# A change to a kernel

A Trainium2 kernel in raw Bass. Each change is traced through the code before it is run; then its result is given, and at the end why.

## The inputs

From the reference program:

~~~python
kernel_name = 'mk_prb_d1_jaxref_r4_e77f19'
_drawn_inputs = setup_inputs
def setup_inputs(seed: int=0):
    np.random.seed(seed)
    _w = jnp.asarray
    def _L0_attn_setup():
        import jax, jax.numpy as jnp
        import numpy as np
        EMBED_DIM = 256
        NUM_HEADS = 16
        HEAD_DIM = EMBED_DIM // NUM_HEADS
        B, T = (2, 512)
        key = jax.random.key(seed)
        kx, kqkv, kout = jax.random.split(key, 3)
        x = jax.random.normal(kx, (B, T, EMBED_DIM), dtype=jnp.float32)
        bound = 1.0 / np.sqrt(EMBED_DIM)
        w_qkv = jax.random.uniform(kqkv, (EMBED_DIM, 3 * EMBED_DIM), dtype=jnp.float32, minval=-bound, maxval=bound)
        w_out = jax.random.uniform(kout, (EMBED_DIM, EMBED_DIM), dtype=jnp.float32, minval=-bound, maxval=bound)
        return {'x': x, 'w_qkv': w_qkv, 'w_out': w_out}
    _L0_attn_in = _L0_attn_setup()
    def _L0_ffn_setup():
        import jax, jax.numpy as jnp
        import numpy as np
        B, T, D, R, E = (32, 256, 256, 64, 8)
        key = jax.random.key(seed)
        ks = jax.random.split(key, 12)
        inp = {}
        inp['x'] = jax.random.normal(ks[0], (B, T, D), dtype=jnp.float32)
        inp['base_W'] = jax.random.normal(ks[1], (D, D), dtype=jnp.float32) * (1.0 / np.sqrt(D))
        inp['base_b'] = jax.random.normal(ks[2], (D,), dtype=jnp.float32) * 0.01
        inp['disc_mu'] = jax.random.normal(ks[3], (E, D), dtype=jnp.float32) * 0.5
        inp['disc_sigma'] = jax.random.uniform(ks[4], (E, D), dtype=jnp.float32, minval=0.5, maxval=1.5)
        inp['down_W'] = jax.random.normal(ks[5], (E, D, R), dtype=jnp.float32) * (1.0 / np.sqrt(D))
        inp['down_b'] = jax.random.normal(ks[6], (E, R), dtype=jnp.float32) * 0.01
        inp['up_W'] = jax.random.normal(ks[7], (E, R, D), dtype=jnp.float32) * (1.0 / np.sqrt(R))
        inp['up_b'] = jax.random.normal(ks[8], (E, D), dtype=jnp.float32) * 0.01
        inp['conv_W'] = jax.random.normal(ks[9], (E, D, D), dtype=jnp.float32) * 0.02
        inp['conv_b'] = jax.random.normal(ks[10], (E, D), dtype=jnp.float32) * 0.01
        return inp
    _L0_ffn_in = _L0_ffn_setup()
    _d = {'L0_attn_x': _L0_attn_in['x'], 'L0_attn_w_qkv': _L0_attn_in['w_qkv'], 'L0_attn_w_out': _L0_attn_in['w_out'], 'L0_ffn_base_W': _L0_ffn_in['base_W'], 'L0_ffn_base_b': _L0_ffn_in['base_b'], 'L0_ffn_disc_mu': _L0_ffn_in['disc_mu'], 'L0_ffn_disc_sigma': _L0_ffn_in['disc_sigma'], 'L0_ffn_down_W': _L0_ffn_in['down_W'], 'L0_ffn_down_b': _L0_ffn_in['down_b'], 'L0_ffn_up_W': _L0_ffn_in['up_W'], 'L0_ffn_up_b': _L0_ffn_in['up_b'], 'L0_ffn_conv_W': _L0_ffn_in['conv_W'], 'L0_ffn_conv_b': _L0_ffn_in['conv_b']}
    _x0 = _d['L0_attn_x']
    _d['L0_attn_x'] = jax.random.normal(jax.random.fold_in(jax.random.key(seed), 1), (1, 4096, 256), dtype=_x0.dtype)
    del _x0
    return _d
def setup_inputs(seed=0):
    import zlib
    import numpy as np
    out = dict(_drawn_inputs(seed))
    spreads = {}
    factors = {'L0_attn_w_qkv': 4.749,
     'L0_attn_w_out': 4.699,
     'L0_ffn_base_b': 31.832,
     'L0_ffn_down_b': 177.226,
     'L0_ffn_up_b': 64.0,
     'L0_ffn_conv_b': 33.527}
    for name, (base, spread) in spreads.items():
        noise = np.random.default_rng([zlib.crc32(name.encode()), seed]).standard_normal(out[name].shape)
        drawn = base * np.exp(spread * noise) if base else spread * noise
        out[name] = jnp.asarray(drawn.astype(out[name].dtype))
    for name, factor in factors.items():
        out[name] = (out[name] * factor).astype(out[name].dtype)
    return out
~~~

## The kernel

This version passes the check below. Parts that the changes do not touch are left out, as marked.

~~~python
import concourse.bass as bass
from concourse import mybir
from contextlib import ExitStack
F32 = mybir.dt.float32
F16 = mybir.dt.float16
BF16 = mybir.dt.bfloat16
U32 = mybir.dt.uint32
ACT = mybir.ActivationFunctionType
ALU = mybir.AluOpType
AX = mybir.AxisListType
T = 4096
C = 256
HEADS = 16
D = C // HEADS
E = 8
R = 64
P = 128
CH = 512
NCH = T // CH
NT = CH // P
J = 4
NG = HEADS // J
NP = NG // 2
EPS = 1e-5
NEG = -3.0e38
SCALE = 0.25
DMA = 16
Q_PARTS = (0, 0, 1)
K_PARTS = (0, 1, 0)
SK = D * len(Q_PARTS)
SM = SK + 2
HALF = 64
HI = 2.0 ** 14
BOUND = 2.0 ** 9
EXPONENT = 0x7F800000
VW = D + 1
ORDER = [(qc, g) for qc in range(NCH) for g in (0, 1)] + [(qc, g) for qc in range(NCH - 1, -1, -1) for g in (2, 3)]
N_ITEMS = len(ORDER)
N_PAIRS = N_ITEMS // 2
STEPS = [NT * (qc + 1) for qc, _ in ORDER]
START = [sum(STEPS[:n]) for n in range(N_ITEMS + 1)]
N_STEPS = START[-1]
LEAD = 4
Q_SLOTS = 8
Q_LOAD = DMA * 6
Q_USE = Q_LOAD + DMA * 4
def pair_chunk(p):
    return ORDER[2 * p][0]
def plan():
    early = []
    at = [[] for _ in range(N_STEPS + 1)]
    for m, (qc, g) in enumerate(ORDER):
        units = [(m, kc, t, r) for kc in [*range(qc), None] for t in range(NT) for r in range(2)]
        first = START[m - 1] - LEAD if m else -LEAD - STEPS[0]
        steps = (START[m] - LEAD) - first
        for k, u in enumerate(units):
            s = first + k * steps // len(units)
            (early if s < 0 else at[s]).append(u)
    for p in range(N_PAIRS // 2, N_PAIRS):
        n = 2 * p + 3
        for t in range(NT):
            at[START[n] + t if n < N_ITEMS else N_STEPS].append((None, p, t, None))
    return early, at
EARLY, AT = plan()
UNITS = EARLY + [u for units in AT for u in units]
LAST_UNIT = {m: max(k for k, u in enumerate(UNITS) if u[0] == m) for m in range(N_ITEMS)}
OUT_UNIT = {(u[1], u[2]): k for k, u in enumerate(UNITS) if u[0] is None}
def wait(eng, sem, value):
    if value > 0:
        eng.wait_ge(sem, value)
class Kept:
    def __init__(self, nc, ctx):
        def sb(name, shape, dt=F32):
            return ctx.enter_context(nc.sbuf_tensor(name, shape, dt))
# ... lines 75 to 79 left out
        self.mask = sb("mask", [P, P], BF16)
        self.cexp = sb("cexp", [P, 1])
        self.k_in = [ctx.enter_context(nc.semaphore(f"k_in{c}")) for c in range(NCH)]
        self.q_in = [ctx.enter_context(nc.semaphore(f"q_in{s}")) for s in range(Q_SLOTS)]
        self.sel_in = ctx.enter_context(nc.semaphore("sel_in"))
        self.const_in = ctx.enter_context(nc.semaphore("const_in"))
        self.rest_out = [ctx.enter_context(nc.semaphore(f"rest_out{n}")) for n in range(2)]
def load_k(sp, kept, parts_d, c):
    for par in range(2):
        for r, part in enumerate(K_PARTS):
            src = parts_d[(2 + part) * C:(3 + part) * C, c * CH:(c + 1) * CH]
            row = par * HALF + r * D
            sp.dma_start(kept.k_st[row:row + D, :, c * CH:(c + 1) * CH],
                         src.rearrange("(h two d) t -> two d h t", two=2, d=D)[par]).then_inc(kept.k_in[c], DMA)
def load_selectors(sp, kept, io):
    for par in range(2):
        row = par * HALF + SK
        sp.dma_start(kept.k_st[row:row + 2, :, :].rearrange("p h t -> p (h t)"), io["selectors"])\
          .then_inc(kept.sel_in, DMA)
def load_q(sp, kept, parts_d, n):
    qc, g = ORDER[n]
    slot = n % Q_SLOTS
    for par in range(2):
        for r, part in enumerate(Q_PARTS):
            src = parts_d[part * C + g * J * D:part * C + (g + 1) * J * D, qc * CH:(qc + 1) * CH]
            row = par * HALF + r * D
            sp.dma_start(kept.q_st[row:row + D, slot, :, :],
                         src.rearrange("(h two d) t -> two d h t", two=2, d=D)[par]).then_inc(kept.q_in[slot], DMA)
def layernorm_projections(nc, io, scratch, kept):
    parts_d, rest_d = scratch
    with ExitStack() as ctx:
        def sb(name, shape, dt=F32):
            return ctx.enter_context(nc.sbuf_tensor(name, shape, dt))
        def sem(name):
            return ctx.enter_context(nc.semaphore(name))
# ... lines 115 to 144 left out
        sq = sb("sq", [P, 2, E])
# ... lines 146 to 155 left out
        index = sb("index", [1, 8], U32)
# ... lines 157 to 165 left out
        tp = ctx.enter_context(nc.psum_tensor("tp", [P, 2, CH], F32))
        qk_ps = ctx.enter_context(nc.psum_tensor("qk_ps", [P, 2, CH], F32))
        vb_ps = ctx.enter_context(nc.psum_tensor("vb_ps", [P, 4, CH], F32))
# ... lines 169 to 271 left out
        def _(act):
            act.dma_start(wqkv[:, :, :], io["w_qkv"].rearrange("(a p) n -> p a n", p=P)).then_inc(wq_in, DMA)
            act.dma_start(ident[:, :], io["identity"]).then_inc(w_in, DMA)
            act.dma_start(wbase[:, :, :], io["base_W"].rearrange("(a p) n -> p a n", p=P)).then_inc(w_in, DMA)
            act.dma_start(muT[:, :, :], io["disc_mu"].rearrange("(a p) n -> p a n", p=P)).then_inc(w_in, DMA)
            act.dma_start(sgT[:, :, :], io["disc_sigma"].rearrange("(a p) n -> p a n", p=P)).then_inc(w_in, DMA)
            act.wait_ge(set_up, 1)
            act.dma_start(bbase[R:R + 1, :], io["base_b"]).then_inc(w_in, DMA)
            act.wait_ge(wq_in, DMA)
            for n in range(2):
                nc.scalar.activation(junk[:, :, 0:C], wqkv[:, :, n * C:(n + 1) * C], ACT.Square,
                                     accum_out=ssq[:, n:n + 1]).then_inc(ssq_ready, 1)
                act.wait_ge(ssq_ready, n + 1)
            def root(c):
                act.wait_ge(var_ready, c + 1)
                nc.scalar.activation(std[:, :], var[:, :], ACT.Sqrt).then_inc(std_ready, 1)
            def take_transposed(c):
                for h in range(2):
                    act.wait_ge(tp_ready, c * 2 + h + 1)
                    nc.scalar.activation(xnT[:, h, c * CH:(c + 1) * CH], tp[:, h, :], ACT.Copy,
                                         accum_out=sum1[:, h, c:c + 1]).then_inc(tp_copied, 1)
                    wait(act, tp_squared, c * 2 + h - 1)
                    nc.scalar.activation(junk[:, h, :], tp[:, h, :], ACT.Square,
                                         accum_out=sum2[:, h, c:c + 1]).then_inc(tp_squared, 1)
            root(0)
            act.wait_ge(total_ready, 1)
            nc.scalar.activation(norm[:, :], total[:, :], ACT.Sqrt).then_inc(norm_ready, 1)
            root(1)
            take_transposed(0)
            for c in range(NCH):
                if c + 2 < NCH:
                    root(c + 2)
                if c + 1 < NCH:
                    take_transposed(c + 1)
                for u in range(4):
                    act.wait_ge(qk_ready, c * 4 + u + 1)
                    wait(act, parts_out[u], c * DMA)
                    nc.scalar.activation(stage[:, u, 0, :], qk_ps[:, u % 2, :], ACT.Copy).then_inc(hi_ready, 1)
                for t in range(NT):
                    act.wait_ge(v_psum, c * NT + t + 1)
                    nc.scalar.activation(kept.v_sb[:, c * NT + t, :, 0:D],
                                         vb_ps[:, t % 4, 0:C].rearrange("p (h d) -> p h d", d=D),
                                         ACT.Copy).then_inc(v_staged, 1)
        @block.gpsimd
        def _(pool):
            nc.gpsimd.memset(kept.v_sb[:, :, :, D:VW], 1.0).then_inc(v_ones, 1)
        @block.vector
        def _(dve):
# ... lines 320 to 324 left out
            LN_STEPS = 7
# ... lines 326 to 377 left out
            def link(ins):
                done[0] += 1
                ins.then_inc(loss_step, 1)
                dve.wait_ge(loss_step, done[0])
# ... lines 382 to 425 left out
        def _(pe):
# ... lines 427 to 450 left out
            for c in range(NCH):
# ... lines 452 to 462 left out
                for t in range(NT):
                    wait(pe, v_staged, c * NT + t - 3)
                    at = c * CH + t * P
                    for h in range(2):
                        last = mm(vb_ps[:, t, 0:C], xnT[:, h, at:at + P], wqkv[:, h, 2 * C:3 * C],
                                  start=(h == 0), stop=(h == 1))
                    last.then_inc(v_psum, 1)
            pe.wait_ge(expert_in, DMA * 5)
            for h in range(2):
                last = mm(tp[0:R + 1, 1, 0:C], wup[:, h, :], wconv[:, h, :], start=(h == 0), stop=(h == 1))
            last.then_inc(wuc_psum, 1)
            pe.wait_ge(v_staged, NCH * NT)
            pe.wait_ge(lo_ready, NCH * 4)
            def hidden(c):
                wait(pe, h_ready, c - 1)
                for h in range(2):
                    last = mm(qk_ps[0:R, c % 2, :], wdown[:, h, :], xnT[:, h, c * CH:(c + 1) * CH],
                              start=(h == 0), stop=(h == 1))
                last.then_inc(h_psum, 1)
            hidden(0)
            pe.wait_ge(wuc_ready, 1)
            for c in range(NCH):
# ... lines 485 to 487 left out
                for t in range(NT):
                    wait(pe, ffn_added, c * NT + t - 3)
                    at = c * CH + t * P
                    for h in range(2):
                        mm(vb_ps[:, t, 0:C], xnT[:, h, at:at + P], wbase[:, h, :], start=(h == 0), stop=False)
                    mm(vb_ps[:, t, 0:C], hT[:, c % 2, t * P:(t + 1) * P], wuc[:, :],
                       start=False, stop=True).then_inc(ffn_ready, 1)
def attention(nc, io, scratch, out, kept):
    parts_d, rest_d = scratch
    with ExitStack() as ctx:
        def sb(name, shape, dt=F32):
            return ctx.enter_context(nc.sbuf_tensor(name, shape, dt))
        def sem(name):
            return ctx.enter_context(nc.semaphore(name))
        q_st, v_sb, k_in, q_in = kept.q_st, kept.v_sb, kept.k_in, kept.q_in
        w_out, ident, mask = kept.w_out, kept.ident_b, kept.mask
        on = sb("on", [P, NCH + 2, CH])
        probs = sb("probs", [P, 2, J, CH])
        o_pair = sb("o_pair", [P, CH])
        o_t = sb("o_t", [P, CH])
        l_rec = sb("l_rec", [P, CH // 32])
        rest = sb("rest", [P, 2, NT, C])
# ... lines 510 to 513 left out
        s1 = ctx.enter_context(nc.psum_tensor("s1", [P, 4, CH], F32))
        s2 = ctx.enter_context(nc.psum_tensor("s2", [P, 3, CH], F32))
        acc = ctx.enter_context(nc.psum_tensor("acc", [P, CH], F32))
        acc_clear = sem("acc_clear")
        rest_in = [sem(f"rest_in{n}") for n in range(2)]
        s1_ready = sem("s1_ready")
        s1_read = sem("s1_read")
        split_step = sem("split_step")
        m_ready = sem("m_ready")
        s2_ready = sem("s2_ready")
        exp_done = sem("exp_done")
        mask_done = sem("mask_done")
        av_done = sem("av_done")
# ... lines 527 to 531 left out
        block = ctx.enter_context(nc.Block())
        def k_at(rows, par, head_pair, at, n):
            return kept.k_st[par * HALF:par * HALF + rows, head_pair, at:at + n]
        def q_at(rows, par, n, r, at, count):
            return q_st[par * HALF:par * HALF + rows, n % Q_SLOTS, r, at:at + count]
        def on_slot(p):
            return p if p < NCH else NCH + p % 2
        def step_at(n, pos):
            qc = ORDER[n][0]
            if pos < NT:
                return qc, pos, pos * P
            return pos // NT - 1, pos % NT, 0
        @block.sync
        def _(sp):
            def load_rest(p):
                qc, slot = pair_chunk(p), p % 2
                use = (p - N_PAIRS // 2) // 2
                wait(sp, out_done[slot], use * NT * DMA)
                sp.dma_start(rest[:, slot, :, :], rest_d[qc * CH:(qc + 1) * CH, :]
                             .rearrange("(t p) n -> p t n", p=P)).then_inc(rest_in[slot], DMA)
            def store(p, t):
                at = pair_chunk(p) * CH + t * P
                sp.wait_ge(s1_read, OUT_UNIT[p, t] + 1)
                sp.dma_start(out[at:at + P, :], rest[:, p % 2, t, :]).then_inc(out_done[p % 2], DMA)
            def place_maxima(m):
                sp.wait_ge(m_ready, m + 1)
                for par in range(2):
                    for part in range(2):
                        row = par * HALF + SK + part
                        base = (part * 2 + par) * 8
                        sp.dma_start(q_st[row:row + 1, m % Q_SLOTS, :, :].rearrange("p r (t n) -> p (r t) n", t=NT),
                                     mrows[base:base + 8, m % 2, :]).then_inc(q_in[m % Q_SLOTS], DMA)
            def follow(units, k):
                for u in units:
                    if u[0] is None:
                        store(u[1], u[2])
                    elif LAST_UNIT[u[0]] == k:
                        place_maxima(u[0])
                    k += 1
                return k
            k = follow(EARLY, 0)
            for c in range(2):
                sp.wait_ge(kept.rest_out[c], DMA * NCH // 2)
            load_rest(N_PAIRS // 2)
            load_rest(N_PAIRS // 2 + 1)
            for n in range(N_ITEMS):
                for pos in range(STEPS[n]):
                    k = follow(AT[START[n] + pos], k)
                    if pos == 0 and n and n + Q_SLOTS - 1 < N_ITEMS:
                        sp.wait_ge(s2_ready, START[n] * 4)
                        load_q(sp, kept, parts_d, n + Q_SLOTS - 1)
                p = (n - 3) // 2
                if n % 2 and N_PAIRS // 2 <= p and p + 2 < N_PAIRS:
                    load_rest(p + 2)
            follow(AT[N_STEPS], k)
            for n in range(2):
                sp.wait_ge(out_done[n], N_PAIRS // 4 * NT * DMA)
        @block.tensor
        def _(pe):
            mm = nc.tensor.matmul
            def maxima(k, m, kc, t, r):
                qc, g = ORDER[m]
                slot = 2 * (k % 2)
                n = P * (t + 1) if kc is None else CH
                at = (qc if kc is None else kc) * CH
                pe.wait_ge(q_in[m % Q_SLOTS], m // Q_SLOTS * Q_USE + Q_LOAD)
                pe.wait_ge(k_in[at // CH], DMA * 6)
                wait(pe, s1_read, k - 1)
                for par in range(2):
                    last = mm(s1[:, slot + par, 0:n], q_at(SK, par, m, r, t * P, P),
                              k_at(SK, par, 2 * g + r, at, n), start=True, stop=kc is not None)
                if kc is None:
                    for par in range(2):
                        last = mm(s1[:, slot + par, n - P:n], ident[:, :], mask[:, :], start=False, stop=True)
                last.then_inc(s1_ready, 1)
            def project(k, p, t):
                slot = 2 * (k % 2)
                pe.wait_ge(on_ready, p + 1)
                wait(pe, s1_read, k - 1)
                first = pair_chunk(p)
                for i, at in enumerate((on_slot(first), on_slot(p))):
                    last = mm(s1[:, slot, 0:C], on[:, at, t * P:(t + 1) * P], w_out[:, i, :],
                              start=(i == 0), stop=(i == 1))
                last.then_inc(s1_ready, 1)
            def unit(k, u):
                if u[0] is None:
                    project(k, u[1], u[2])
                else:
                    maxima(k, *u)
            def scores(n, pos, r):
                qc, g = ORDER[n]
                kc, i, q0 = step_at(n, pos)
                e = (START[n] + pos) * J + 2 * r
                wait(pe, exp_done, e - 1)
                for par in range(2):
                    mm(s2[:, (e + par) % 3, q0:CH], k_at(SM, par, 2 * g + r, kc * CH + i * P, P),
                       q_at(SM, par, n, r, q0, CH - q0), start=True, stop=True).then_inc(s2_ready, 1)
            def weigh(n, pos, half):
                _, g = ORDER[n]
                mu = START[n] + pos
                kc, i, q0 = step_at(n, pos)
                middle = (q0 + CH) // 2
                a, b = ((q0, middle), (middle, CH))[half]
                if half == 0:
                    if pos < NT:
                        pe.wait_ge(mask_done, n * NT + pos + 1)
                    else:
                        pe.wait_ge(exp_done, (mu + 1) * J)
                    if pos == 0:
                        wait(pe, acc_read, n)
                for j in range(J):
                    last = mm(acc[32 * j:32 * j + VW, a:b], v_sb[:, kc * NT + i, g * J + j, :],
                              probs[:, mu % 2, j, a:b], start=(pos == 0 and half == 0),
                              stop=(pos == STEPS[n] - 1 and half == 1), tile_position=(0, 32 * j))
                if half:
                    last.then_inc(av_done, 1)
            pe.wait_ge(kept.const_in, DMA * 3)
            pe.wait_ge(kept.sel_in, DMA * 2)
            pe.wait_ge(acc_clear, 1)
            k = 0
            for u in EARLY:
                unit(k, u)
                k += 1
            before = None
            for n in range(N_ITEMS):
                pe.wait_ge(q_in[n % Q_SLOTS], (n // Q_SLOTS + 1) * Q_USE)
                for pos in range(STEPS[n]):
                    units = AT[START[n] + pos]
                    for r in range(2):
                        scores(n, pos, r)
                        if before:
                            weigh(*before, r)
                        for u in units[r:r + 1] if r == 0 else units[1:]:
                            unit(k, u)
                            k += 1
                    before = n, pos
            for r in range(2):
                weigh(*before, r)
            for u in AT[N_STEPS]:
                unit(k, u)
                k += 1
        @block.scalar
        def _(act):
            scale = act.alloc_register("score_scale")
            act.reg_load(scale, kept.cexp[0:1, 0:1].bitcast(U32))
            for n in range(N_ITEMS):
                for pos in range(STEPS[n]):
                    mu = START[n] + pos
                    q0 = step_at(n, pos)[2]
                    wait(act, av_done, mu - 1)
                    for j in range(J):
                        e = mu * J + j
                        act.wait_ge(s2_ready, e + 1)
                        nc.scalar.activation(probs[:, mu % 2, j, q0:CH], s2[:, e % 3, q0:CH], ACT.Exp,
                                             scale=scale).then_inc(exp_done, 1)
        @block.gpsimd
        def _(pool):
            def normalise(n):
                pool.wait_ge(l_ready, n + 1)
                wait(pool, on_ready, n // 2)
                dst = o_pair[:, :].rearrange("p (b h d) -> p b h d", h=2, d=D)[:, :, n % 2, :]
                o = o_t[:, :].rearrange("p (b c) -> p b c", c=32)[:, :, 0:D]
                nc.gpsimd.tensor_tensor(dst, o, l_rec[:, :].unsqueeze(2).broadcast_to([P, CH // 32, D]),
                                        ALU.mult).then_inc(scaled, 1)
            for n in range(N_ITEMS):
                for i in range(NT):
                    mu = START[n] + i
                    pool.wait_ge(exp_done, (mu + 1) * J)
                    sq = probs[:, mu % 2, :, i * P:(i + 1) * P]
                    nc.gpsimd.affine_select(out=sq, in_=sq, compare_op=ALU.is_ge, fill=0.0, base=0,
                                            pattern=[[0, J], [1, P]], channel_multiplier=-1)\
                        .then_inc(mask_done, 1)
                    if i == 2 and n:
                        normalise(n - 1)
            normalise(N_ITEMS - 1)
        @block.vector
        def _(dve):
            v = nc.vector
            SPLIT_STEPS = 3
            def maxima(k, m, kc, t, r):
                slot = 2 * (k % 2)
                n = P * (t + 1) if kc is None else CH
                row = ORDER[m][0] if kc is None else kc
                dst = maxes[:, row, :].rearrange("p (par c) -> p par c", par=2)[:, :, r * NT + t]
                dve.wait_ge(s1_ready, k + 1)
                v.tensor_reduce(out=dst, in_=s1[:, slot:slot + 2, 0:n], axis=AX.X, op=ALU.max).then_inc(s1_read, 1)
            def add_projection(k, p, t):
                slot = 2 * (k % 2)
                if t == 0:
                    dve.wait_ge(rest_in[p % 2], ((p - N_PAIRS // 2) // 2 + 1) * DMA)
                dve.wait_ge(s1_ready, k + 1)
                v.tensor_tensor(rest[:, p % 2, t, :], s1[:, slot, 0:C], rest[:, p % 2, t, :], ALU.add)\
                    .then_inc(s1_read, 1)
            def split_maxima(m):
                done = [0]
                def link(ins):
                    done[0] += 1
                    ins.then_inc(split_step, 1)
                    dve.wait_ge(split_step, m * SPLIT_STEPS + done[0])
                qc = ORDER[m][0]
                dve.wait_ge(s1_read, LAST_UNIT[m] + 1)
                wait(dve, m_ready, m)
                link(v.tensor_reduce(out=negmax[:, :], in_=maxes[:, 0:qc + 1, :].rearrange("p k c -> p c k"),
                                     axis=AX.X, op=ALU.max, negate=True))
                link(v.tensor_scalar(mparts[:, 0:16], negmax[:, :], 1.0 / HI, None, ALU.mult))
                link(v.scalar_tensor_tensor(mparts[:, 16:32], mparts[:, 0:16], -HI, negmax[:, :],
                                            op0=ALU.mult, op1=ALU.add))
                assert done[0] == SPLIT_STEPS
                if m >= 2:
                    dve.wait_ge(q_in[(m - 2) % Q_SLOTS], ((m - 2) // Q_SLOTS + 1) * Q_USE)
                for b in range(4):
                    last = v.transpose(mrows[:, m % 2, 32 * b:32 * b + 32], mparts[32 * b:32 * b + 32, :])
                last.then_inc(m_ready, 1)
            def take_acc(n):
                dve.wait_ge(av_done, START[n + 1])
                wait(dve, scaled, n)
                v.transpose(o_t[:, :], acc[:, :]).then_inc(acc_read, 1)
            def invert_sums(n):
                dve.wait_ge(acc_read, n + 1)
                v.reciprocal(l_rec[:, :], o_t[:, :].rearrange("p (b c) -> p b c", c=32)[:, :, D]).then_inc(l_ready, 1)
            def put_back(p):
                if p == 0:
                    for c in range(2):
                        dve.wait_ge(kept.rest_out[c], DMA * NCH // 2)
                dve.wait_ge(scaled, 2 * p + 2)
                if p >= NCH + 2:
                    dve.wait_ge(s1_ready, OUT_UNIT[p - 2, NT - 1] + 1)
                v.transpose(on[:, on_slot(p), :], o_pair[:, :]).then_inc(on_ready, 1)
            def follow(units, k):
                for u in units:
                    if u[0] is None:
                        add_projection(k, u[1], u[2])
                    else:
                        maxima(k, *u)
                        if LAST_UNIT[u[0]] == k:
                            split_maxima(u[0])
                    k += 1
                return k
            v.memset(acc[:, :], 0.0).then_inc(acc_clear, 1)
            k = follow(EARLY, 0)
            for n in range(N_ITEMS):
                for pos in range(STEPS[n]):
                    if n:
                        if pos == 1:
                            take_acc(n - 1)
                        if pos == 2:
                            invert_sums(n - 1)
                        if pos == 3 and n % 2 == 0:
                            put_back(n // 2 - 1)
                    k = follow(AT[START[n] + pos], k)
            take_acc(N_ITEMS - 1)
            invert_sums(N_ITEMS - 1)
            put_back(N_PAIRS - 1)
            follow(AT[N_STEPS], k)
def build(nc, io, out):
    parts_d = nc.dram_tensor("qk_parts", (4 * C, T), F16).ap()
    rest_d = nc.dram_tensor("rest_scratch", (T, C), F32).ap()
    scratch = (parts_d, rest_d)
    with ExitStack() as ctx:
        kept = Kept(nc, ctx)
        layernorm_projections(nc, io, scratch, kept)
        attention(nc, io, scratch, out, kept)
def kernel(**inputs):
# ... lines 795 to 798 left out
    def halves(w):
        return w.reshape(E, 2, P, -1).transpose(0, 2, 1, 3).reshape(E * P, -1)
# ... lines 801 to 805 left out
    mask = np.zeros((P, P), ml_dtypes.bfloat16)
    mask[np.triu_indices(P, 1)] = NEG
# ... lines 808 to 827 left out
    io = {k: nc.dram_tensor(f"in_{k}", v.shape, mybir.dt.from_np(v.dtype), kind="ExternalInput").ap()
          for k, v in arrays.items()}
    out = nc.dram_tensor("out_0", (T, C), F32, kind="ExternalOutput").ap()
# ... lines 831 to 834 left out
~~~

## The check

Each version is built for the chip and then run in the instruction-level simulator with its race detector on. The run must end, and the outputs must be finite and agree with the reference within bounds. A version can fail by a data race, a semaphore race, a deadlock, NaN or inf, wrong values, a read of memory that it has not written, or a refusal by the build. The simulator fills memory that was never written with NaN and refuses most reads of bytes that still belong to an earlier tile.

## Change 1, to the kernel above

~~~diff
--- before.py
+++ after.py
@@ -1,5 +1,6 @@
 import concourse.bass as bass
 from concourse import mybir
+from collections import deque
 from contextlib import ExitStack
 F32 = mybir.dt.float32
 F16 = mybir.dt.float16
@@ -40,31 +41,206 @@
 STEPS = [NT * (qc + 1) for qc, _ in ORDER]
 START = [sum(STEPS[:n]) for n in range(N_ITEMS + 1)]
 N_STEPS = START[-1]
-LEAD = 4
+PROBS = 4
 Q_SLOTS = 8
 Q_LOAD = DMA * 6
 Q_USE = Q_LOAD + DMA * 4
+SCORE_BANKS = 3
+UNIT_SLOTS = 2
+REST_SLOTS = 2
 def pair_chunk(p):
     return ORDER[2 * p][0]
-def plan():
-    early = []
-    at = [[] for _ in range(N_STEPS + 1)]
-    for m, (qc, g) in enumerate(ORDER):
-        units = [(m, kc, t, r) for kc in [*range(qc), None] for t in range(NT) for r in range(2)]
-        first = START[m - 1] - LEAD if m else -LEAD - STEPS[0]
-        steps = (START[m] - LEAD) - first
-        for k, u in enumerate(units):
-            s = first + k * steps // len(units)
-            (early if s < 0 else at[s]).append(u)
-    for p in range(N_PAIRS // 2, N_PAIRS):
-        n = 2 * p + 3
-        for t in range(NT):
-            at[START[n] + t if n < N_ITEMS else N_STEPS].append((None, p, t, None))
-    return early, at
-EARLY, AT = plan()
-UNITS = EARLY + [u for units in AT for u in units]
-LAST_UNIT = {m: max(k for k, u in enumerate(UNITS) if u[0] == m) for m in range(N_ITEMS)}
-OUT_UNIT = {(u[1], u[2]): k for k, u in enumerate(UNITS) if u[0] is None}
+def first_query(n, pos):
+    return pos * P if pos < NT else 0
+class Weights:
+    signal = 90
+    score_latency = 175
+    score_column = 0.417
+    row = 7
+    mask = 300
+    weigh_switch = 100
+    weigh_start = 130
+    exp_start, exp_column, exp_least = 100, 0.85, 220
+    max_start, max_column = 115, 1.04
+    split, rows = 1900, 3000
+    take, invert, put = 710, 250, 710
+    select, normalise = 650, 620
+    add, project = 420, 1000
+    queries, rest = 9000, 8000
+    spare = 600
+class Plan:
+    def __init__(self):
+        self.units = []
+        self.before = [[] for _ in range(2 * N_STEPS + 1)]
+        self.take_at, self.invert_at, self.put_at, self.queries_at, self.rest_at = ({} for _ in range(5))
+        self.normalise_at = {}
+        self.run()
+        self.last_unit = {u[0]: k for k, u in enumerate(self.units)}
+        self.out_unit = {(u[1], u[2]): k for k, u in enumerate(self.units) if u[0] is None}
+    def run(self):
+        W, NEVER = Weights, 1e18
+        steps = [(n, pos) for n in range(N_ITEMS) for pos in range(STEPS[n])]
+        width = [CH - first_query(n, pos) for n, pos in steps]
+        passes = deque((m, kc, t, r) for m, (qc, _) in enumerate(ORDER)
+                       for kc in [*range(qc), None] for t in range(NT) for r in range(2))
+        projections = deque()
+        to_read = {m: 2 * steps_ for m, steps_ in enumerate(STEPS)}
+        to_read[None] = 0
+        free = dict(pe=0.0, act=0.0, dve=0.0, pool=0.0)
+        made, read = [], []
+        scored, exped, selected, weighed = [], [], {}, []
+        rows, taken, queries = {}, {}, {m: 0.0 for m in range(Q_SLOTS)}
+        rested = {p: 0.0 for p in range(N_PAIRS // 2, N_PAIRS // 2 + REST_SLOTS)}
+        duties = []
+        pair = step = part = 0
+        in_row_tiles = True
+        def exp_time(s):
+            return max(W.exp_start + W.exp_column * width[s], W.exp_least)
+        def columns(u):
+            return 2 * (P * (u[2] + 1) if u[1] is None else CH)
+        def read_time(u):
+            return W.add if u[0] is None else W.max_start + W.max_column * columns(u)
+        def at(times, index):
+            if index < 0:
+                return 0.0
+            return times[index] + W.signal if index < len(times) else NEVER
+        while True:
+            now = free["pe"]
+            u, unit_at = None, NEVER
+            if projections and max(projections[0][0], rested.get(projections[0][1][1], NEVER)) <= now:
+                u = projections[0][1]
+                unit_at = max(now, at(read, len(made) - UNIT_SLOTS), rested.get(u[1], NEVER))
+            elif passes:
+                u = passes[0]
+                unit_at = max(now, at(read, len(made) - UNIT_SLOTS), queries.get(u[0], NEVER))
+            elif projections:
+                u = projections[0][1]
+                unit_at = max(now, projections[0][0], at(read, len(made) - UNIT_SLOTS), rested.get(u[1], NEVER))
+            score_at = NEVER
+            if pair < 2 * N_STEPS:
+                score_at = max(now, at(exped, 2 * pair + 1 - SCORE_BANKS), rows.get(steps[pair // 2][0], NEVER))
+            weigh_at, piece, whole = NEVER, 0.0, 0
+            if step < N_STEPS and step < pair // 2:
+                n, pos = steps[step]
+                weigh_at = max(now, selected.get(step, NEVER) if pos < NT else at(exped, step * J + J - 1))
+                if pos == 0 and n:
+                    weigh_at = max(weigh_at, taken.get(n - 1, NEVER))
+                whole = width[step]
+                pieces = 2 if whole > 2 * P else 1
+                piece = W.weigh_switch * in_row_tiles + W.weigh_start + 4 * W.score_column * whole / pieces
+            act_dry, dve_dry = free["act"], free["dve"]
+            for e in range(len(exped), len(scored)):
+                act_dry = max(act_dry, scored[e] + W.signal) + exp_time(e // J)
+            for k in range(len(read), len(made)):
+                dve_dry = max(dve_dry, made[k] + W.signal) + read_time(self.units[k])
+            if score_at <= now and unit_at <= now:
+                score_first = act_dry <= dve_dry
+            else:
+                score_first = score_at <= unit_at
+            feed_at = score_at if score_first else unit_at
+            behind = pair // 2 - step
+            weigh = weigh_at < NEVER and (
+                behind >= PROBS or (weigh_at <= feed_at and behind >= PROBS - 1) or
+                (weigh_at < feed_at and weigh_at + piece <= max(act_dry - W.spare if score_at < NEVER else 0, feed_at)))
+            work = []
+            if weigh:
+                work.append((weigh_at, 0, "weigh", None))
+            elif feed_at < NEVER:
+                work.append((feed_at, 0, "score" if score_first else "unit", None))
+            if len(exped) < len(scored):
+                e = len(exped)
+                begin = max(free["act"], scored[e] + W.signal, at(weighed, e // J - PROBS))
+                if begin < NEVER:
+                    work.append((begin, 1, "exp", None))
+            own = []
+            if len(read) < len(made):
+                own.append((max(free["dve"], made[len(read)] + W.signal), 1, "read", None))
+            for ready, urgent, kind, n in duties:
+                own.append((max(free["dve"], ready), urgent, kind, n))
+            if own:
+                begin, _, kind, n = min(own)
+                work.append((begin, 2, kind, n))
+            if not work:
+                break
+            begin, engine, kind, n = min(work, key=lambda w: w[:2])
+            if kind == "score":
+                in_row_tiles = True
+                scored += [begin + W.score_column * width[pair // 2] + W.score_latency] * 2
+                free["pe"] = begin + max(W.row + W.score_column * width[pair // 2], 60)
+                pair += 1
+                m = steps[(pair - 1) // 2][0] + Q_SLOTS
+                if pair == 2 * START[m - Q_SLOTS + 1] and m < N_ITEMS:
+                    queries[m] = begin + W.queries
+                    self.queries_at.setdefault(max(len(read) - 1, 0), []).append(m)
+            elif kind == "unit":
+                in_row_tiles = True
+                self.before[pair].append(None)
+                self.units.append(u)
+                if u[0] is None:
+                    projections.popleft()
+                    length = W.project
+                else:
+                    passes.popleft()
+                    length = max(W.row + W.score_column * columns(u) / 2, 60) + (W.mask if u[1] is None else 0)
+                free["pe"] = begin + length
+                made.append(begin + length + W.score_latency)
+            elif kind == "weigh":
+                in_row_tiles = False
+                first = CH - whole + part * whole // pieces
+                part += 1
+                self.before[pair].append((step, first, first + whole // pieces))
+                free["pe"] = begin + piece
+                if part == pieces:
+                    part = 0
+                    weighed.append(begin + piece + W.score_latency)
+                    n, pos = steps[step]
+                    if pos == STEPS[n] - 1:
+                        duties.append((weighed[-1] + W.signal, 0, "take", n))
+                    step += 1
+            elif kind == "exp":
+                e = len(exped)
+                free["act"] = begin + exp_time(e // J)
+                exped.append(free["act"])
+                if steps[e // J][1] < NT and e % J == J - 1:
+                    free["pool"] = max(free["pool"], free["act"] + W.signal) + W.select
+                    selected[e // J] = free["pool"] + W.signal
+            elif kind == "read":
+                u = self.units[len(read)]
+                free["dve"] = begin + read_time(u)
+                read.append(free["dve"])
+                if u[0] is None and u[2] == NT - 1 and u[1] + REST_SLOTS < N_PAIRS:
+                    rested[u[1] + REST_SLOTS] = free["dve"] + W.rest
+                    self.rest_at.setdefault(len(read) + 3, []).append(u[1] + REST_SLOTS)
+                to_read[u[0]] -= 1
+                if u[0] is not None and to_read[u[0]] == 0:
+                    duties.append((0.0, 0, "split", u[0]))
+            else:
+                ready, urgent = next(d[:2] for d in duties if d[2:] == (kind, n))
+                duties.remove((ready, urgent, kind, n))
+                if kind == "split":
+                    free["dve"] = begin + W.split
+                    rows[n] = free["dve"] + W.rows
+                elif kind == "take":
+                    free["dve"] = begin + W.take
+                    taken[n] = free["dve"] + W.signal
+                    self.take_at.setdefault(len(read) - 1, []).append(n)
+                    duties.append((free["dve"], 2, "invert", n))
+                elif kind == "invert":
+                    free["dve"] = begin + W.invert
+                    self.invert_at.setdefault(len(read) - 1, []).append(n)
+                    free["pool"] = max(free["pool"], free["dve"] + W.signal) + W.normalise
+                    self.normalise_at.setdefault(sum(pos < NT for _, pos in steps[:len(exped) // J]), []).append(n)
+                    if n % 2:
+                        duties.append((free["pool"] + W.signal, 2, "put", n // 2))
+                elif kind == "put":
+                    free["dve"] = begin + W.put
+                    self.put_at.setdefault(len(read) - 1, []).append(n)
+                    if n >= N_PAIRS // 2:
+                        projections += [(free["dve"] + W.signal, (None, n, t, None)) for t in range(NT)]
+        assert step == N_STEPS and len(read) == len(self.units) and not duties
+        self.length = max(free.values())
+PLAN = Plan()
+UNITS = PLAN.units
 def wait(eng, sem, value):
     if value > 0:
         eng.wait_ge(sem, value)
@@ -502,7 +678,7 @@
         q_st, v_sb, k_in, q_in = kept.q_st, kept.v_sb, kept.k_in, kept.q_in
         w_out, ident, mask = kept.w_out, kept.ident_b, kept.mask
         on = sb("on", [P, NCH + 2, CH])
-        probs = sb("probs", [P, 2, J, CH])
+        probs = sb("probs", [P, PROBS, J, CH])
         o_pair = sb("o_pair", [P, CH])
         o_t = sb("o_t", [P, CH])
         l_rec = sb("l_rec", [P, CH // 32])
@@ -549,9 +725,9 @@
                 wait(sp, out_done[slot], use * NT * DMA)
                 sp.dma_start(rest[:, slot, :, :], rest_d[qc * CH:(qc + 1) * CH, :]
                              .rearrange("(t p) n -> p t n", p=P)).then_inc(rest_in[slot], DMA)
-            def store(p, t):
+            def store(k, p, t):
                 at = pair_chunk(p) * CH + t * P
-                sp.wait_ge(s1_read, OUT_UNIT[p, t] + 1)
+                sp.wait_ge(s1_read, k + 1)
                 sp.dma_start(out[at:at + P, :], rest[:, p % 2, t, :]).then_inc(out_done[p % 2], DMA)
             def place_maxima(m):
                 sp.wait_ge(m_ready, m + 1)
@@ -561,29 +737,20 @@
                         base = (part * 2 + par) * 8
                         sp.dma_start(q_st[row:row + 1, m % Q_SLOTS, :, :].rearrange("p r (t n) -> p (r t) n", t=NT),
                                      mrows[base:base + 8, m % 2, :]).then_inc(q_in[m % Q_SLOTS], DMA)
-            def follow(units, k):
-                for u in units:
-                    if u[0] is None:
-                        store(u[1], u[2])
-                    elif LAST_UNIT[u[0]] == k:
-                        place_maxima(u[0])
-                    k += 1
-                return k
-            k = follow(EARLY, 0)
             for c in range(2):
                 sp.wait_ge(kept.rest_out[c], DMA * NCH // 2)
-            load_rest(N_PAIRS // 2)
-            load_rest(N_PAIRS // 2 + 1)
-            for n in range(N_ITEMS):
-                for pos in range(STEPS[n]):
-                    k = follow(AT[START[n] + pos], k)
-                    if pos == 0 and n and n + Q_SLOTS - 1 < N_ITEMS:
-                        sp.wait_ge(s2_ready, START[n] * 4)
-                        load_q(sp, kept, parts_d, n + Q_SLOTS - 1)
-                p = (n - 3) // 2
-                if n % 2 and N_PAIRS // 2 <= p and p + 2 < N_PAIRS:
-                    load_rest(p + 2)
-            follow(AT[N_STEPS], k)
+            for p in range(N_PAIRS // 2, N_PAIRS // 2 + REST_SLOTS):
+                load_rest(p)
+            for k, u in enumerate(UNITS):
+                for m in PLAN.queries_at.get(k, ()):
+                    sp.wait_ge(s2_ready, START[m - Q_SLOTS + 1] * J)
+                    load_q(sp, kept, parts_d, m)
+                for p in PLAN.rest_at.get(k, ()):
+                    load_rest(p)
+                if u[0] is None:
+                    store(k, u[1], u[2])
+                elif PLAN.last_unit[u[0]] == k:
+                    place_maxima(u[0])
             for n in range(2):
                 sp.wait_ge(out_done[n], N_PAIRS // 4 * NT * DMA)
         @block.tensor
@@ -596,7 +763,7 @@
                 at = (qc if kc is None else kc) * CH
                 pe.wait_ge(q_in[m % Q_SLOTS], m // Q_SLOTS * Q_USE + Q_LOAD)
                 pe.wait_ge(k_in[at // CH], DMA * 6)
-                wait(pe, s1_read, k - 1)
+                wait(pe, s1_read, k - UNIT_SLOTS + 1)
                 for par in range(2):
                     last = mm(s1[:, slot + par, 0:n], q_at(SK, par, m, r, t * P, P),
                               k_at(SK, par, 2 * g + r, at, n), start=True, stop=kc is not None)
@@ -607,32 +774,26 @@
             def project(k, p, t):
                 slot = 2 * (k % 2)
                 pe.wait_ge(on_ready, p + 1)
-                wait(pe, s1_read, k - 1)
+                wait(pe, s1_read, k - UNIT_SLOTS + 1)
                 first = pair_chunk(p)
                 for i, at in enumerate((on_slot(first), on_slot(p))):
                     last = mm(s1[:, slot, 0:C], on[:, at, t * P:(t + 1) * P], w_out[:, i, :],
                               start=(i == 0), stop=(i == 1))
                 last.then_inc(s1_ready, 1)
-            def unit(k, u):
-                if u[0] is None:
-                    project(k, u[1], u[2])
-                else:
-                    maxima(k, *u)
             def scores(n, pos, r):
                 qc, g = ORDER[n]
                 kc, i, q0 = step_at(n, pos)
                 e = (START[n] + pos) * J + 2 * r
-                wait(pe, exp_done, e - 1)
+                wait(pe, exp_done, e + 2 - SCORE_BANKS)
                 for par in range(2):
-                    mm(s2[:, (e + par) % 3, q0:CH], k_at(SM, par, 2 * g + r, kc * CH + i * P, P),
+                    mm(s2[:, (e + par) % SCORE_BANKS, q0:CH], k_at(SM, par, 2 * g + r, kc * CH + i * P, P),
                        q_at(SM, par, n, r, q0, CH - q0), start=True, stop=True).then_inc(s2_ready, 1)
-            def weigh(n, pos, half):
+            def weigh(mu, a, b):
+                n = next(n for n in range(N_ITEMS) if START[n] <= mu < START[n + 1])
                 _, g = ORDER[n]
-                mu = START[n] + pos
+                pos = mu - START[n]
                 kc, i, q0 = step_at(n, pos)
-                middle = (q0 + CH) // 2
-                a, b = ((q0, middle), (middle, CH))[half]
-                if half == 0:
+                if a == q0:
                     if pos < NT:
                         pe.wait_ge(mask_done, n * NT + pos + 1)
                     else:
@@ -641,35 +802,30 @@
                         wait(pe, acc_read, n)
                 for j in range(J):
                     last = mm(acc[32 * j:32 * j + VW, a:b], v_sb[:, kc * NT + i, g * J + j, :],
-                              probs[:, mu % 2, j, a:b], start=(pos == 0 and half == 0),
-                              stop=(pos == STEPS[n] - 1 and half == 1), tile_position=(0, 32 * j))
-                if half:
+                              probs[:, mu % PROBS, j, a:b], start=(pos == 0 and a == q0),
+                              stop=(pos == STEPS[n] - 1 and b == CH), tile_position=(0, 32 * j))
+                if b == CH:
                     last.then_inc(av_done, 1)
             pe.wait_ge(kept.const_in, DMA * 3)
             pe.wait_ge(kept.sel_in, DMA * 2)
             pe.wait_ge(acc_clear, 1)
             k = 0
-            for u in EARLY:
-                unit(k, u)
-                k += 1
-            before = None
-            for n in range(N_ITEMS):
-                pe.wait_ge(q_in[n % Q_SLOTS], (n // Q_SLOTS + 1) * Q_USE)
-                for pos in range(STEPS[n]):
-                    units = AT[START[n] + pos]
-                    for r in range(2):
-                        scores(n, pos, r)
-                        if before:
-                            weigh(*before, r)
-                        for u in units[r:r + 1] if r == 0 else units[1:]:
-                            unit(k, u)
-                            k += 1
-                    before = n, pos
-            for r in range(2):
-                weigh(*before, r)
-            for u in AT[N_STEPS]:
-                unit(k, u)
-                k += 1
+            for h in range(2 * N_STEPS + 1):
+                for piece in PLAN.before[h]:
+                    if piece:
+                        weigh(*piece)
+                        continue
+                    u = UNITS[k]
+                    if u[0] is None:
+                        project(k, u[1], u[2])
+                    else:
+                        maxima(k, *u)
+                    k += 1
+                if h < 2 * N_STEPS:
+                    n = next(n for n in range(N_ITEMS) if 2 * START[n] <= h < 2 * START[n + 1])
+                    if h == 2 * START[n]:
+                        pe.wait_ge(q_in[n % Q_SLOTS], (n // Q_SLOTS + 1) * Q_USE)
+                    scores(n, h // 2 - START[n], h % 2)
         @block.scalar
         def _(act):
             scale = act.alloc_register("score_scale")
@@ -678,11 +834,11 @@
                 for pos in range(STEPS[n]):
                     mu = START[n] + pos
                     q0 = step_at(n, pos)[2]
-                    wait(act, av_done, mu - 1)
+                    wait(act, av_done, mu - PROBS + 1)
                     for j in range(J):
                         e = mu * J + j
                         act.wait_ge(s2_ready, e + 1)
-                        nc.scalar.activation(probs[:, mu % 2, j, q0:CH], s2[:, e % 3, q0:CH], ACT.Exp,
+                        nc.scalar.activation(probs[:, mu % PROBS, j, q0:CH], s2[:, e % SCORE_BANKS, q0:CH], ACT.Exp,
                                              scale=scale).then_inc(exp_done, 1)
         @block.gpsimd
         def _(pool):
@@ -697,13 +853,12 @@
                 for i in range(NT):
                     mu = START[n] + i
                     pool.wait_ge(exp_done, (mu + 1) * J)
-                    sq = probs[:, mu % 2, :, i * P:(i + 1) * P]
+                    sq = probs[:, mu % PROBS, :, i * P:(i + 1) * P]
                     nc.gpsimd.affine_select(out=sq, in_=sq, compare_op=ALU.is_ge, fill=0.0, base=0,
                                             pattern=[[0, J], [1, P]], channel_multiplier=-1)\
                         .then_inc(mask_done, 1)
-                    if i == 2 and n:
-                        normalise(n - 1)
-            normalise(N_ITEMS - 1)
+                    for m in PLAN.normalise_at.get(n * NT + i + 1, ()):
+                        normalise(m)
         @block.vector
         def _(dve):
             v = nc.vector
@@ -729,7 +884,7 @@
                     ins.then_inc(split_step, 1)
                     dve.wait_ge(split_step, m * SPLIT_STEPS + done[0])
                 qc = ORDER[m][0]
-                dve.wait_ge(s1_read, LAST_UNIT[m] + 1)
+                dve.wait_ge(s1_read, PLAN.last_unit[m] + 1)
                 wait(dve, m_ready, m)
                 link(v.tensor_reduce(out=negmax[:, :], in_=maxes[:, 0:qc + 1, :].rearrange("p k c -> p c k"),
                                      axis=AX.X, op=ALU.max, negate=True))
@@ -755,34 +910,22 @@
                         dve.wait_ge(kept.rest_out[c], DMA * NCH // 2)
                 dve.wait_ge(scaled, 2 * p + 2)
                 if p >= NCH + 2:
-                    dve.wait_ge(s1_ready, OUT_UNIT[p - 2, NT - 1] + 1)
+                    dve.wait_ge(s1_ready, PLAN.out_unit[p - 2, NT - 1] + 1)
                 v.transpose(on[:, on_slot(p), :], o_pair[:, :]).then_inc(on_ready, 1)
-            def follow(units, k):
-                for u in units:
-                    if u[0] is None:
-                        add_projection(k, u[1], u[2])
-                    else:
-                        maxima(k, *u)
-                        if LAST_UNIT[u[0]] == k:
-                            split_maxima(u[0])
-                    k += 1
-                return k
             v.memset(acc[:, :], 0.0).then_inc(acc_clear, 1)
-            k = follow(EARLY, 0)
-            for n in range(N_ITEMS):
-                for pos in range(STEPS[n]):
-                    if n:
-                        if pos == 1:
-                            take_acc(n - 1)
-                        if pos == 2:
-                            invert_sums(n - 1)
-                        if pos == 3 and n % 2 == 0:
-                            put_back(n // 2 - 1)
-                    k = follow(AT[START[n] + pos], k)
-            take_acc(N_ITEMS - 1)
-            invert_sums(N_ITEMS - 1)
-            put_back(N_PAIRS - 1)
-            follow(AT[N_STEPS], k)
+            for k, u in enumerate(UNITS):
+                if u[0] is None:
+                    add_projection(k, u[1], u[2])
+                else:
+                    maxima(k, *u)
+                    if PLAN.last_unit[u[0]] == k:
+                        split_maxima(u[0])
+                for n in PLAN.take_at.get(k, ()):
+                    take_acc(n)
+                for n in PLAN.invert_at.get(k, ()):
+                    invert_sums(n)
+                for p in PLAN.put_at.get(k, ()):
+                    put_back(p)
 def build(nc, io, out):
     parts_d = nc.dram_tensor("qk_parts", (4 * C, T), F16).ap()
     rest_d = nc.dram_tensor("rest_scratch", (T, C), F32).ap()
~~~

### Trace

**Step 1. Hunks in order.**
- Import of `deque`.
- `LEAD` and `plan()` go. `PROBS=4`, `SCORE_BANKS=3`, `UNIT_SLOTS=2`, `REST_SLOTS=2` arrive, with a timed model `Plan` that yields `units`, `before`, `take_at`, `invert_at`, `put_at`, `queries_at`, `rest_at`, `normalise_at`.
- `probs` grows from 2 to 4 slots.
- SP: `load_rest` moves to the front; stores, `load_q` and later `load_rest` are keyed by unit.
- PE: `weigh(mu, a, b)` takes pieces from the plan; maxima and projection units are interleaved by `before[h]`.
- ACT: `wait(act, av_done, mu - PROBS + 1)`, slot `mu % PROBS`.
- Pool: `normalise` is keyed by the count of diagonal selects.
- DVE: one loop over `UNITS`, then takes, inverts and puts by key.

**Step 2. Space.** F32 `probs` goes from 16 KiB to 32 KiB per partition. The dtypes of `k_st` and `q_st` are left out. With the F16 that a non-casting load from `parts_d` implies, they are 64 and 16 KiB. `v_sb` is at most 34 KiB, `on` 20, `rest` 8, `o_pair` and `o_t` 4. That is about 180 KiB plus small tensors, against about 208. PSUM stays at 4+3+1 banks.

**Step 3. Is a `probs` slot reused too early?** For mu=4, ACT waits `av_done >= 1`, so step 0 is weighed before slot 0 is rewritten. For mu=575 it waits 572, which covers step 571, and 571 % 4 = 575 % 4 = 3. Pool reads `mu % PROBS` after `exp_done >= (mu+1)*J`. Diagonal weighing waits `mask_done`, so the slot is safe.

**Step 4. Score banks.** `e + 2 - SCORE_BANKS` is e-1, the old count. Scores e and e+1 use banks last held by e-3 and e-2; `exp_done >= e-1` covers both.

**Step 5. Do the pieces cover the columns with the right flags?** Width 512 gives [0,256) and [256,512). Width 384 gives [128,320) and [320,512). Widths 256 and 128 give one piece each. `start` holds only for pos 0 with a=q0=0, and each j sits in its own quadrant. The later piece finds clear bits and overwrites. `b == CH` is true only on the last piece, so `av_done` rises once per step.

**Step 6. Queries.** `load_q(m)` waits `s2_ready >= START[m-7]*J`, i.e. all scores of item m-8. Those scores required 160 per use of the slot, so both parts of `q_in` are complete by then. Item 8 waits `START[1]*4 = 16`. The key is the last unit read in the model; place_maxima at that same unit belongs to a later item than the one being scored, so no cycle shows.

**Step 7. Rest.** `load_rest(p+2)` has key `len(read)+3`. Four projections of p+1 come before any of p+2, so the load precedes DVE's need. It waits `out_done` for 64 per earlier use, all from stores already issued. The front loads wait `rest_out`, which belongs to the first phase. Whether the shifted buffers after `probs` land on a first-phase staging buffer depends on lines left out.

**Step 8. Does Pool's order hold?** The final normalise has key 128, and the loop reaches 31*4+3+1 = 128. Keys are never 0, since four diagonal steps precede any invert. Each normalise sits after selects already made in the model.

**Step 9. Does DVE's emitted order match the model's order?** The model records
`self.take_at.setdefault(len(read) - 1, []).append(n)` and the same key form for inverts. The emitter runs, for one k, `for n in PLAN.take_at.get(k, ()): take_acc(n)` and only afterwards `for n in PLAN.invert_at.get(k, ()): invert_sums(n)`. The model's order inside one key is therefore lost. If take(n), invert(n), take(n+1) occur with no unit read between, the emitted order is take(n), take(n+1), invert(n).

What would happen: `take_acc(n+1)` does `wait(dve, scaled, n+1)`. `scaled` reaches n+1 through normalise(n), which does `pool.wait_ge(l_ready, n + 1)`. That comes from invert_sums(n), which now stands behind take_acc(n+1) on DVE. This is a cycle.

**Step 10. Can two takes share a key?** Early and in the middle, maxima reads run continuously (item 16 has 64 units), so keys differ. At the end, units are limited. Projections come only after a put, and a put follows only an odd item: `if n % 2: duties.append(... "put" ...)`. So take(30) creates no units. Only two sources could place a read between invert(30) and take(31): leftover maxima, or pair 14's four projections.

Maxima: item 31 cannot be scored before `rows[31]`, which follows its last read, its split and 3000 ns. The maxima for items 30 and 31 have 8 units each, model reads of 381, 647, 914 and 1180 ns twice, about 6.2 us plus 1.9 us of split. Item 29's scoring alone is 8 steps, about 14.6 us of exponentials and more with bank stalls. Item 30 is smaller than item 29, so its maxima finish sooner than item 29's exponentials and gain a lead. They are exhausted before item 30 is fully weighed.

Projections of pair 14: after take(29) come 710+250+about 800+710 ns to put(14), then four PE projections at 1000 ns each and reads at 420 ns, roughly 8 us. Item 30 has four diagonal steps, 6.0 us of pure exponentials. The three-bank latency adds to this, and the four projections occupy PE for 4 us during the same item. Take(30) then falls around or after the last projection's read, and invert(30) 710 ns later still. While DVE is dry, the choice `act_dry <= dve_dry` favours the unit, which also puts projections first.

**Step 11. Following the end.** With no unit left, `len(read)-1` stays fixed. `take_at[k]` holds 30 and 31, `invert_at[k]` 30 and 31, `put_at[k]` 15. DVE executes take_acc(30), then take_acc(31). The latter waits `scaled >= 31` while only 30 normalisations have run. Pool waits `l_ready >= 31` and has 30. Put 15 never runs, so PE waits `on_ready >= 16` and SP waits for its stores. The model's own assertion passes, because it checks only its internal order. If maxima run out earlier, items 28 and 29 can meet the same fate.

**Step 12. Could starvation reverse the model itself?** Inverts have urgency 2 behind reads, but small diagonal units leave DVE gaps in each item, so invert precedes the next take in the model. The fault lies in the grouping by key.

**Step 13. Weighing.** Slots, banks, piece flags and query reuse close. The grouped takes and inverts form a wait cycle once two takes share a key, which the tail timing makes very likely. The residual doubt is the exact moment of pair 14's last read. The forecast is a hang near the last items.

Verdict before the run: it deadlocks (chance of passing: 22 in 100).

### Result

The version deadlocked.

~~~text
DeadlockException: Deadlock detected!
simulate(): machine quiescent with 42 timeline(s) still parked — deadlock:
  core 0 I-16733: parked on SemWait { wait: SyncWait { sync_type: semaphore, id: 169, ant_name: Some("mask_done"), wait_mode: sem_ge_imm, wait_value: Some(126), wait_reg: None }, receive_overhead_ns: 29 }
  core 0 I-1912: parked on SemWait { wait: SyncWait { sync_type: semaphore, id: 164, ant_name: Some("s1_read"), wait_mode: sem_ge_imm, wait_value: Some(1181), wait_reg: None }, receive_overhead_ns: 0 }
  core 0 I-21950: parked on SemWait { wait: SyncWait { sync_type: semaphore, id: 167, ant_name: Some("s2_ready"), wait_mode: sem_ge_imm, wait_value: Some(2303), wait_reg: None }, receive_overhead_ns: 8 }
[cut]
~~~

## Trying a fix

Steps 9 to 11 found this fault. The cut message agrees: PE waits `mask_done` 126 at step 573, ACT `s2_ready` 2303, and SP likely `s1_read` 1181, pair 15's first store. DVE's `take_acc(31)` stands before `invert_sums(30)`, where Pool's `normalise(30)` is waiting. One ordered list restores the model's order.

~~~diff
--- before.py
+++ after.py
@@ -73,5 +73,5 @@
         self.units = []
         self.before = [[] for _ in range(2 * N_STEPS + 1)]
-        self.take_at, self.invert_at, self.put_at, self.queries_at, self.rest_at = ({} for _ in range(5))
+        self.duties_at, self.queries_at, self.rest_at = ({} for _ in range(3))
         self.normalise_at = {}
         self.run()
@@ -224,9 +224,9 @@
                     free["dve"] = begin + W.take
                     taken[n] = free["dve"] + W.signal
-                    self.take_at.setdefault(len(read) - 1, []).append(n)
+                    self.duties_at.setdefault(len(read) - 1, []).append((kind, n))
                     duties.append((free["dve"], 2, "invert", n))
                 elif kind == "invert":
                     free["dve"] = begin + W.invert
-                    self.invert_at.setdefault(len(read) - 1, []).append(n)
+                    self.duties_at.setdefault(len(read) - 1, []).append((kind, n))
                     free["pool"] = max(free["pool"], free["dve"] + W.signal) + W.normalise
                     self.normalise_at.setdefault(sum(pos < NT for _, pos in steps[:len(exped) // J]), []).append(n)
@@ -235,5 +235,5 @@
                 elif kind == "put":
                     free["dve"] = begin + W.put
-                    self.put_at.setdefault(len(read) - 1, []).append(n)
+                    self.duties_at.setdefault(len(read) - 1, []).append((kind, n))
                     if n >= N_PAIRS // 2:
                         projections += [(free["dve"] + W.signal, (None, n, t, None)) for t in range(NT)]
@@ -921,10 +921,6 @@
                     if PLAN.last_unit[u[0]] == k:
                         split_maxima(u[0])
-                for n in PLAN.take_at.get(k, ()):
-                    take_acc(n)
-                for n in PLAN.invert_at.get(k, ()):
-                    invert_sums(n)
-                for p in PLAN.put_at.get(k, ()):
-                    put_back(p)
+                for kind, n in PLAN.duties_at.get(k, ()):
+                    {"take": take_acc, "invert": invert_sums, "put": put_back}[kind](n)
 def build(nc, io, out):
     parts_d = nc.dram_tensor("qk_parts", (4 * C, T), F16).ap()
~~~

DVE now emits take 30, invert 30, take 31, invert 31, put 15, so `l_ready` reaches 31, Pool passes `normalise(30)` and issues select 126, and PE can finish item 31. A put may now precede a take of the same key; it needs only normalisations of earlier items. Buffers and counts are unchanged. The remaining risk is a race or wrong values in the last four projections, which the hang kept from running; their slot and rest counts close. Chance of passing: 90 in 100.

The patched version passed the check.

The pass confirms that one list in model order lets items 30 and 31 finish; the patched version was not run on a chip. It cures the fault and gives up nothing of the change. The forecast's "it needs only normalisations of earlier items" is false: from pair 10 `put_back` also waits for `s1_ready`. `Plan` still omits the `scaled` wait of `take_acc` and the `on_ready` wait of `normalise`, a place to mend.

## Why change 1 failed

The deciding rule comes from the code: each engine meets its waits in program order, so a wait whose supplier stands behind another blocked wait can close a cycle. Before the change, DVE's loop put each take at position 1 and its invert at position 2, and the tail called them in turn, so no later take could come between. A chip would hang too, since the semaphore waits are real.

The trace in hindsight. The trace's forecast was right. Step 9 decided it, with steps 10 and 11 placing it at items 30 and 31; step 10's timing was an estimate.

Step 11 is false in "The latter waits `scaled >= 31`": `take_acc(31)` stops at its earlier wait, `av_done` 576, because PE is held at step 573. It is also false in "PE waits `on_ready >= 16`": PE is parked on `mask_done`. The trace missed that `normalise(30)`, placed before select 126, blocks the selects.

The failing result settles that pair 14's projections were read before the stall. It does not show that both takes share key 1179; `take_acc(30)` may have run under an earlier key. The patched version's pass settles the doubts that steps 2 and 7 left about space and left-out buffers, as far as the check sees them.

To carry over. When a planned instruction order is stored in one table per kind and replayed table by table, check every key that can hold several kinds, above all at the tail, where the counter used as the key stops advancing. Follow the first wait each engine meets in the replayed order.
